# A change to a kernel

A Trainium2 kernel in raw Bass. Each change is traced through the code before it is run; then its result is given, and at the end why.

## The inputs

From the reference program:

~~~python
kernel_name = 'mk_gnn_ffn_d1_gnn_r32_b0f516'
~~~

The reference program's inputs, by name, type and shape:

~~~text
x: float32 [3125, 256]
src: int32 [53125]
dst: int32 [53125]
L0_gnn_Wq: float32 [256, 256]
L0_gnn_bq: float32 [256]
L0_gnn_Wk: float32 [256, 256]
L0_gnn_bk: float32 [256]
L0_gnn_Wv: float32 [256, 256]
L0_gnn_bv: float32 [256]
L0_gnn_Wskip: float32 [256, 256]
L0_gnn_bskip: float32 [256]
L0_gnn_ln1_g: float32 [256]
L0_gnn_ln1_b: float32 [256]
L0_gnn_W1: float32 [256, 1024]
L0_gnn_b1: float32 [1024]
L0_gnn_W2: float32 [1024, 256]
L0_gnn_b2: float32 [256]
L0_gnn_ln2_g: float32 [256]
L0_gnn_ln2_b: float32 [256]
L0_ffn_Wr: float32 [256, 8]
L0_ffn_br: float32 [8]
L0_ffn_W1: float32 [8, 256, 256]
L0_ffn_b1: float32 [8, 256]
L0_ffn_g1: float32 [8, 256]
L0_ffn_be1: float32 [8, 256]
L0_ffn_m1: float32 [8, 256]
L0_ffn_v1: float32 [8, 256]
L0_ffn_W2: float32 [8, 256, 256]
L0_ffn_b2: float32 [8, 256]
L0_ffn_g2: float32 [8, 256]
L0_ffn_be2: float32 [8, 256]
L0_ffn_m2: float32 [8, 256]
L0_ffn_v2: float32 [8, 256]
L0_ffn_Wo: float32 [8, 256, 256]
L0_ffn_bo: float32 [8, 256]
~~~

## The kernel

This version passes the check below. Parts that the changes do not touch are left out, as marked.

~~~python
from contextlib import ExitStack
import concourse.bass as bass
from concourse import mybir
F32 = mybir.dt.float32
BF16 = mybir.dt.bfloat16
F32R = mybir.dt.float32r
I32 = mybir.dt.int32
ALU = mybir.AluOpType
ACT = mybir.ActivationFunctionType
AX = mybir.AxisListType
P = 128
N, HID, E = 3125, 256, 53125
H, D = 4, 64
FF = 4 * HID
NB, BP = 25, 128
# ... lines 16 to 18 left out
KC = HID // P
LT = 2
TL = LT * P
TILES = (E + TL - 1) // TL
TG, TP = 2, TILES // 2
STEPS = TILES + NB - 1
CP = 8
C = STEPS // CP
SG, SP_ = 2, STEPS // 2
# ... lines 28 to 30 left out
R = H * W
HW_ = D + 1
HALFW = H * HW_
KVW = 2 * HALFW
NEG = -1.0e30
FAR = 8192.0
PV_LAG = CP + 6
SUM_LAG = CP + 8
ADD_LAG = SUM_LAG + 1
LATE = STEPS - SUM_LAG + 1
NQ, NA, NO = 4, 2, 4
FC = FF // P
CW = 4 * BP
CH = [3, 4, 4, 4, 4, 3, 3]
NC = len(CH)
NPT = NC * FC
S_LAG = 2
NE = 8
XP = [(0, 4), (4, 12), (12, 20), (20, NB)]
SGRP = [(0, 4), (4, 8), (8, 12), (12, 16), (16, 20), (20, NB)]
KVB = 4
QEARLY = 9
NP = 2 * NE
NJ = NE * NC
LATE_X = {(0, 0): NC - 2, (0, 1): NC - 2, (3, 0): NC - 1, (3, 1): NC - 1}
LATE_R = {2: NC - 2, 5: NC - 1}
NBA = NB - CH[-1] - CH[-2]
BIAS = NC + 2
LG_AT = [g + 2 * (g >= NC - 2) for g in range(NC)]
LG_DONE = (NC, NC + 4)
LN_EPS = 1e-5
BN_EPS = 1e-3
SCALE = float(D) ** -0.5
def held(eng, turn):
    eng.sem_inc(turn, 1)
def project(nc, ctx, io, keep):
    c = ExitStack()
    with c:
        def sb(name, shape, dt=F32):
            return c.enter_context(nc.sbuf_tensor(name, shape, dt))
        def pb(name, shape):
            return c.enter_context(nc.psum_tensor(name, shape, F32))
        def sem(name):
            return ctx.enter_context(nc.semaphore(name))
        kvst = sb("kvst", [BP, KVB, KVW])
        drelb = sb("drelb", [SP_, SG, TL], BF16)
        xs = sb("xs", [BP, NB, HID])
        wkv = sb("wkv", [P, KC, 2 * HID])
        bkv = sb("bkv", [BP, 2 * HID])
        bqf = sb("bqf", [P, 2 * HID])
        st = sb("st", [BP, NB, 6])
        mv = sb("mv", [BP, NB, 2])
        ve = sb("ve", [BP, NB])
        mh = sb("mh", [BP, NB])
        rs = sb("rs", [BP, NB])
        xn = sb("xn", [BP, 4, HID])
        dint = sb("dint", [TP, TG, TL], I32)
        sint = sb("sint", [TP, TG, TL], I32)
        pint = sb("pint", [TP, TG, 1], I32)
        pf = sb("pf", [TP, TG, 1])
        ne = sb("ne", [TP, TG, TL])
        rec = sb("rec", [TP, TG, 3 * TL])
        io25 = sb("io25", [TP, NB], I32)
        io25f = sb("io25f", [TP, NB])
        before = sb("before", [TP, TG, NB])
        ioS = sb("ioS", [NB, STEPS], I32)
        ioSf = sb("ioSf", [NB, STEPS])
        ioG = sb("ioG", [SP_, SG], I32)
        ioGf = sb("ioGf", [SP_, SG])
        first = sb("first", [NB, 1])
        begun = sb("begun", [NB, STEPS])
        bs = sb("bs", [SP_, SG])
        bm = sb("bm", [SP_, SG])
        tidx = sb("tidx", [SP_, SG], I32)
        grec = sb("grec", [SP_, SG, 3 * TL])
        drel = sb("drel", [SP_, SG, TL])
        mins = sb("mins", [SP_, 3, LT, SG])
        n0row = sb("n0row", [1, LT * STEPS + 1])
        pbrow = sb("pbrow", [1, LT * STEPS])
        v1 = sb("v1", [P, LT * STEPS])
# ... lines 111 to 119 stand in the diff
        s_kvo = keep["s_kvo"] = [sem(f"s_kvo{b}") for b in range(KVB)]
        s_drel = keep["s_drel"] = sem("s_drel")
        s_init, s_iota, s_const, s_pad = sem("s_init"), sem("s_iota"), sem("s_const"), sem("s_pad")
        s_st, s_mv, s_ve, s_rs = sem("s_st"), sem("s_mv"), sem("s_ve"), sem("s_rs")
        s_xn, s_tr, s_xt, s_pr, s_row = sem("s_xn"), sem("s_tr"), sem("s_xt"), sem("s_pr"), sem("s_row")
        s_vf, s_vs = sem("s_vf"), sem("s_vs")
        vf, mhv = keep["vf"], keep["mhv"]
        s_ne, s_made, s_before, s_begun = sem("s_ne"), sem("s_made"), sem("s_before"), sem("s_begun")
        s_tabpe, s_tile, s_rel, s_mins = sem("s_tabpe"), sem("s_tile"), sem("s_rel"), sem("s_mins")
        s_srcI, s_dstR, s_edge = sem("s_srcI"), sem("s_dstR"), sem("s_edge")
        ident, iotaF, iotaP, one = keep["ident"], keep["iotaF"], keep["iotaP"], keep["one"]
        ones = keep["ones"]
        acc, wqs, bqs, onesr = keep["acc"], keep["wqs"], keep["bqs"], keep["onesr"]
        x_v = io["x"][0:FULL * BP].rearrange("(t p) d -> p t d", p=BP)
        x_r = io["x"][FULL * BP:N]
        kv_v = io["kv"].rearrange("(t p) d -> p t d", p=BP)
        rec_v = io["rec"].rearrange("(g p) d -> p g d", p=TP)
        drel_v = io["drel"].rearrange("(g p) d -> p g d", p=SP_)
        dst, src = io["dst"], io["src"]
        WHOLE = TP * TL
        LAST = (TILES - 1) * TL
        def by_step(row):
            return row.rearrange("p (s l) -> p l s", l=LT)
        def as_made(ps, n):
            return ps[0:n, 0:LT * STEPS].rearrange("p (l s) -> p l s", l=LT)
        AT_COUNT, AT_TILES, AT_TABLES, AT_ROWS = 4, 6, 15, 17
        AT_RECORDS, AT_FIRSTS, AT_INDEX, AT_RELATIVE, AT_PLACES, AT_ENDS = 2, 5, 7, 13, 16, 18
        block = c.enter_context(nc.Block())
        @block.sync
        def _(sp):
            def piece(k):
                a, b = XP[k]
                sp.dma_start(xs[:, a:min(b, FULL), :], x_v[:, a:min(b, FULL), :]).then_inc(s_x[k], 16)
                if b > FULL:
                    sp.wait_ge(s_pad, 3)
                    sp.dma_start(xs[0:REST, FULL, :], x_r).then_inc(s_x[k], 16)
# ... lines 156 to 174 stand in the diff
                if t == AT_RECORDS:
                    sp.wait_ge(s_made, 3)
                    sp.dma_start(rec_v, rec[:, :, :]).then_inc(s_rec, 16)
                if t == AT_RELATIVE:
                    sp.wait_ge(s_rel, 3)
                    sp.dma_start(drel_v, drelb[:, :, :]).then_inc(s_drel, 16)
        @block.gpsimd
        def _(pool):
            nc.gpsimd.iota(iop[:, :], pattern=[[0, 1]], base=0, channel_multiplier=1).then_inc(s_iota, 1)
            nc.gpsimd.iota(iof[:, :], pattern=[[1, P]], base=0, channel_multiplier=0).then_inc(s_iota, 1)
            nc.gpsimd.memset(dint[:, 1, :], int(FAR)).then_inc(s_init, 1)
            nc.gpsimd.memset(sint[:, 1, :], 0).then_inc(s_init, 1)
            nc.gpsimd.memset(pint[:, :, :], -1).then_inc(s_init, 1)
            nc.gpsimd.memset(mh[:, :], -0.5).then_inc(s_pad, 1)
            nc.gpsimd.memset(kvst[:, :, :], 0.0).then_inc(s_pad, 1)
            nc.gpsimd.memset(xs[:, FULL, :], 0.0).then_inc(s_pad, 1)
            nc.gpsimd.iota(io25[:, :], pattern=[[BP, NB]], base=0, channel_multiplier=0).then_inc(s_iota, 1)
            nc.gpsimd.iota(ioS[:, :], pattern=[[1, STEPS]], base=0, channel_multiplier=0).then_inc(s_iota, 1)
            nc.gpsimd.iota(ioG[:, :], pattern=[[SP_, SG]], base=0, channel_multiplier=1).then_inc(s_iota, 1)
            nc.gpsimd.memset(bqf[:, :], 0.0).then_inc(s_pad, 1)
            nc.gpsimd.memset(keep["b2f"][:, :], 0.0)
            def roots(k):
                a, b = SGRP[k]
                pool.wait_ge(s_mv, b)
                nc.gpsimd.tensor_scalar(ve[:, a:b], mv[:, a:b, 1], LN_EPS, None, ALU.add).then_inc(s_ve, 1)
                pool.wait_ge(s_ve, k + 1)
                nc.gpsimd.tensor_tensor(rs[:, a:b], ve[:, a:b], mh[:, a:b], ALU.pow).then_inc(s_rs, 1)
            pool.wait_ge(s_pad, 1)
            roots(0)
            nc.gpsimd.memset(acc[:, :, HID:HALFW], 0.0)
            roots(1)
            roots(2)
            roots(3)
            pool.wait_ge(s_tile, 2)
            pool.wait_ge(s_rec, 16)
            for g in range(SG):
                nc.gpsimd.indirect_dma_start(
                    out=grec[:, g, :], out_offset=None, in_=io["rec"],
                    in_offset=bass.IndirectOffsetOnAxis(ap=tidx[:, g:g + 1], axis=0)).then_inc(s_grec, 16)
            roots(4)
            roots(5)
            nc.gpsimd.memset(mhv[:, :, :], -0.5).then_inc(s_vs, 1)
            pool.wait_ge(s_vf, 32)
            nc.gpsimd.tensor_scalar(vf[:, :, :], vf[:, :, :], BN_EPS, None, ALU.add).then_inc(s_vs, 1)
            pool.wait_ge(s_vs, 2)
            nc.gpsimd.tensor_tensor(vf[:, :, :], vf[:, :, :], mhv[:, :, :], ALU.pow)
        @block.scalar
# ... lines 222 to 227 stand in the diff
                act.wait_ge(s_tr, t + 1)
                nc.scalar.activation(acc[:, t, 0:HID], psT[t % 2][:, 0:HID], ACT.Copy).then_inc(s_xt, 1)
            for t in range(NB):
                part(t)
                if t == 3:
                    act.dma_start(wqs[:, :, 0:HID], io["L0_gnn_Wq"].rearrange("(k p) n -> p k n", p=P)).then_inc(s_wqs, 16)
                    act.dma_start(wqs[:, :, HID:2 * HID], io["L0_gnn_Wskip"].rearrange("(k p) n -> p k n", p=P)).then_inc(s_wqs, 16)
                    for k, a in enumerate(("v1", "v2")):
                        act.dma_start(vf[:, k, :], io["L0_ffn_" + a].rearrange("e (a b) -> (e a) b", b=16)).then_inc(s_vf, 16)
                    act.wait_ge(s_pad, 4)
                    for r in (0, 32):
                        act.dma_start(bqf[r:r + 1, 0:HID], io["L0_gnn_bq"].partition_broadcast(1)).then_inc(s_bqs, 16)
                        act.dma_start(bqf[r:r + 1, HID:2 * HID], io["L0_gnn_bskip"].partition_broadcast(1)).then_inc(s_bqs, 16)
# ... lines 241 to 247 stand in the diff
                        act.wait_ge(s_tabpe, 4)
# ... lines 249 to 255 stand in the diff
                pe.wait_ge(s_xn, t + 1)
                if t >= 2:
                    pe.wait_ge(s_xt, t - 1)
                for k in range(KC):
                    last = nc.tensor.transpose(psT[t % 2][:, k * P:(k + 1) * P], xn[:, t % 4, k * P:(k + 1) * P], ident[:, :])
# ... lines 261 to 270 stand in the diff
            rows(0)
            pe.wait_ge(s_wkv, 32)
            for t in range(NB):
                if t + 1 < NB:
                    rows(t + 1)
                products(t)
                if t == AT_COUNT:
                    pe.wait_ge(s_before, 1)
                    for g in range(TG):
                        last = nc.tensor.matmul(psX[0][0:NB, 0:1], before[:, g, :], ones[0:TP, 0:1],
                                                start=(g == 0), stop=(g == TG - 1))
                    last.then_inc(s_tabpe, 1)
                if t == AT_TILES:
                    pe.wait_ge(s_begun, 2)
                    for g in range(SG):
                        nc.tensor.matmul(psX[1][0:SP_, g:g + 1], begun[:, g * SP_:(g + 1) * SP_], ones[0:NB, 0:1],
                                         start=True, stop=True)
                    nc.tensor.matmul(psX[2][0:1, 0:STEPS], ones[0:NB, 0:1], begun[:, :], start=True, stop=True).then_inc(s_tabpe, 1)
                if t == AT_TABLES:
                    pe.wait_ge(s_mins, 3 * LT)
                    for k in range(3):
                        for l in range(LT):
                            for g in range(SG):
                                a = drel[:, g, l * P:(l + 1) * P] if k == 1 else grec[:, g, k * TL + l * P:k * TL + (l + 1) * P]
                                at = l * STEPS + g * SP_
# ... lines 296 to 304 stand in the diff
                                last = nc.tensor.matmul(ps[0:1, at:at + SP_], mins[:, k, l, g:g + 1], ident[0:SP_, 0:SP_],
                                                        start=True, stop=True)
                    last.then_inc(s_tabpe, 1)
        @block.vector
        def _(dve):
            dve.wait_ge(s_iota, 2)
            nc.vector.tensor_copy(iotaP[:, :], iop[:, :]).then_inc(s_const, 1)
            nc.vector.tensor_copy(iotaF[:, :], iof[:, :]).then_inc(s_const, 1)
            nc.vector.memset(ones[:, :], 1.0).then_inc(s_const, 1)
            dve.wait_ge(s_const, 3)
            nc.vector.tensor_scalar(ident[:, :], iotaF[:, :], iotaP[:, 0:1], None, ALU.is_equal).then_inc(s_const, 1)
            def stats(t):
                nc.vector.bn_stats(st[:, t, :], xs[:, t, :]).then_inc(s_st, 1)
            def aggregate(t):
                dve.wait_ge(s_st, t + 1)
                nc.vector.bn_aggr(mv[:, t, :], st[:, t, :]).then_inc(s_mv, 1)
            def arrived(t):
                for k, (a, b) in enumerate(XP):
                    if t == a:
                        dve.wait_ge(s_x[k], 32 if b > FULL else 16)
            def norm(t):
                for k, (a, b) in enumerate(SGRP):
                    if t == a:
                        dve.wait_ge(s_rs, k + 1)
                if t >= 4:
                    dve.wait_ge(s_tr, t - 3)
                nc.vector.tensor_scalar(xn[:, t % 4, :], xs[:, t, :], mv[:, t, 0:1], rs[:, t:t + 1],
                                        ALU.subtract, ALU.mult).then_inc(s_xn, 1)
            def rows(t):
                b = t % KVB
# ... lines 335 to 343 stand in the diff
                nc.vector.tensor_copy(rec[:, :, 0:TL], sint[:, :, :]).then_inc(s_made, 1)
                nc.vector.tensor_copy(rec[:, :, TL:2 * TL], dint[:, :, :]).then_inc(s_made, 1)
                nc.vector.tensor_copy(pf[:, :, :], pint[:, :, :]).then_inc(s_ne, 1)
                dve.wait_ge(s_iota, 5)
                nc.vector.tensor_copy(io25f[:, :], io25[:, :]).then_inc(s_const, 1)
                dve.wait_ge(s_made, 2)
                dve.wait_ge(s_ne, 1)
                nc.vector.tensor_tensor(ne[:, :, 1:TL], rec[:, :, TL + 1:2 * TL], rec[:, :, TL:2 * TL - 1], ALU.not_equal).then_inc(s_ne, 1)
                nc.vector.tensor_tensor(ne[:, :, 0:1], rec[:, :, TL:TL + 1], pf[:, :, :], ALU.not_equal).then_inc(s_ne, 1)
                dve.wait_ge(s_const, 5)
                nc.vector.tensor_tensor(before[:, :, :], io25f[:, :].unsqueeze(1).broadcast_to([TP, TG, NB]),
                                        rec[:, :, 2 * TL - 1:2 * TL].broadcast_to([TP, TG, NB]), ALU.is_gt).then_inc(s_before, 1)
                dve.wait_ge(s_ne, 3)
                nc.vector.tensor_scalar(rec[:, :, 2 * TL:3 * TL], ne[:, :, :], NEG, None, ALU.mult).then_inc(s_made, 1)
                nc.vector.tensor_copy(ioSf[:, :], ioS[:, :]).then_inc(s_const, 1)
                nc.vector.tensor_copy(ioGf[:, :], ioG[:, :]).then_inc(s_const, 1)
            def firsts():
                dve.wait_ge(s_tabpe, 1)
                dve.wait_ge(s_const, 7)
                nc.vector.tensor_tensor(first[:, :], psX[0][0:NB, 0:1], iotaP[0:NB, :], ALU.add).then_inc(s_begun, 1)
                dve.wait_ge(s_begun, 1)
                nc.vector.tensor_scalar(begun[:, :], ioSf[:, :], first[:, 0:1], None, ALU.is_ge).then_inc(s_begun, 1)
            def tiles():
                dve.wait_ge(s_tabpe, 2)
                nc.vector.tensor_scalar(bs[:, :], psX[1][0:SP_, 0:SG], -1.0, None, ALU.add).then_inc(s_tile, 1)
                nc.vector.tensor_scalar(keep["brow"][:, :], psX[2][0:1, 0:STEPS], -1.0, None, ALU.add)
                dve.wait_ge(s_tile, 1)
                nc.vector.tensor_tensor(tidx[:, :], ioGf[:, :], bs[:, :], ALU.subtract).then_inc(s_tile, 1)
                nc.vector.tensor_scalar(bm[:, :], bs[:, :], -float(BP), None, ALU.mult).then_inc(s_tile, 1)
                nc.vector.memset(n0row[:, :], NEG)
                nc.vector.memset(one[:, :], 1.0)
            def query_rows():
                dve.wait_ge(s_wqs, 32)
                for k in range(KC):
                    a = HID + k * P
                    nc.vector.tensor_tensor(wqs[:, k, a:a + P], wqs[:, k, a:a + P], ident[:, :], ALU.add)
                dve.wait_ge(s_bqs, 64)
                nc.vector.tensor_copy(bqs[:, :], bqf[:, :]).then_inc(s_const, 1)
                nc.vector.tensor_copy(onesr[:, :], ones[:, 0:1].broadcast_to([P, P]))
                dve.wait_ge(s_const, 8)
                nc.vector.tensor_tensor(bqs[32:33, :], bqf[32:33, :], bqs[32:33, :], ALU.subtract)
            def relative():
                dve.wait_ge(s_grec, 16 * SG)
                dve.wait_ge(s_tile, 3)
                for g in range(SG):
                    nc.vector.tensor_scalar(drel[:, g, :], grec[:, g, TL:2 * TL], bm[:, g:g + 1], None, ALU.add).then_inc(s_rel, 1)
                for l in range(LT):
                    at = 2 * TL + l * P
                    nc.vector.tensor_reduce(mins[:, 0, l, :], grec[:, :, at:at + P], AX.X, ALU.min).then_inc(s_mins, 1)
                    nc.vector.tensor_reduce(mins[:, 1, l, :], grec[:, :, at + 1:at + P], AX.X, ALU.min).then_inc(s_mins, 1)
                    nc.vector.tensor_copy(mins[:, 2, l, :], grec[:, :, at]).then_inc(s_mins, 1)
                dve.wait_ge(s_rel, 2)
                nc.vector.tensor_copy(drelb[:, :, :], drel[:, :, :]).then_inc(s_rel, 1)
                nc.vector.memset(keep["fwd"][:, :, :, 0:1], NEG).then_inc(s_edge, 1)
                nc.vector.memset(keep["bwd"][:, :, :, 0:1], NEG).then_inc(s_edge, 1)
            def places():
                dve.wait_ge(s_tabpe, 3)
                nc.vector.tensor_copy(by_step(keep["dstR"][:, :]), as_made(psX[1], P)).then_inc(s_dstR, 1)
                nc.vector.tensor_scalar(by_step(v1[:, :]), as_made(psX[1], P), 0.0, NEG, ALU.is_lt, ALU.mult).then_inc(s_dstR, 1)
                nc.vector.tensor_scalar(by_step(v2[:, :]), as_made(psX[1], P), BP - 1.0, NEG, ALU.is_gt, ALU.mult).then_inc(s_dstR, 1)
            def ends():
                dve.wait_ge(s_tabpe, 4)
                dve.wait_ge(s_edge, 2)
                nc.vector.tensor_copy(by_step(n0row[:, 0:LT * STEPS]), as_made(psX[1], 1)).then_inc(s_edge, 1)
                nc.vector.tensor_copy(by_step(pbrow[:, :]), as_made(psX[0], 1)).then_inc(s_edge, 1)
                dve.wait_ge(s_dstR, 3)
                nc.vector.tensor_tensor(keep["valN"][:, :], v1[:, :], v2[:, :], ALU.add)
            nxt = n0row[:, 1:LT * STEPS + 1].rearrange("p (c w) -> p c w", w=W)
            pasts = pbrow[:, :].rearrange("p (c w) -> p c w", w=W)
            def backward(h):
                if h == 0:
                    dve.wait_ge(s_edge, 4)
                    nc.vector.tensor_copy(keep["nxt"][:, :, :], nxt)
                nc.vector.tensor_tensor(keep["bwd"][:, :, h, 1:W + 1], pasts[:, :, ::-1], nxt[:, :, ::-1], ALU.add)
            arrived(0)
            for t in range(4):
# ... lines 420 to 438 stand in the diff
                for p, work in ((AT_RECORDS, records), (AT_FIRSTS, firsts), (AT_INDEX, tiles), (9, query_rows), (AT_RELATIVE, relative),
                                (AT_PLACES, places), (AT_ENDS, ends)):
                    if t == p:
                        work()
                if AT_ENDS < t <= AT_ENDS + H:
                    backward(t - AT_ENDS - 1)
(V_ALPHA, V_F1, V_CARRY, V_INH, V_CIN, V_F2, V_B1, V_BACK, V_IV, V_FD, V_FMIN, V_OH0, V_NEXT, V_BIN, V_G,
 V_DIFF, V_FAC) = range(1, 18)
NV = 17
(T_IN, T_TAIL, T_CARRY, T_HEAD, T_IV, T_OUT, T_FAC) = range(1, 8)
NT = 7
def attend(nc, ctx, io, keep):
    c = ExitStack()
    with c:
        def sb(name, shape, dt=F32):
            return c.enter_context(nc.sbuf_tensor(name, shape, dt))
        def pb(name, shape):
            return c.enter_context(nc.psum_tensor(name, shape, F32))
        def sem(name):
            return ctx.enter_context(nc.semaphore(name))
        ident, iotaF, iotaP, one = keep["ident"], keep["iotaF"], keep["iotaP"], keep["one"]
        q3, acc, brow = keep["q3"], keep["acc"], keep["brow"]
        wqs, bqs, onesr = keep["wqs"], keep["bqs"], keep["onesr"]
        s_kvo, s_drel = keep["s_kvo"], keep["s_drel"]
        dstR, valN = keep["dstR"], keep["valN"]
        ring = sb("ring", [P, W, CR + 1, HALFW])
        idx = sb("idx", [P, 2, W], I32)
        stc = sb("stc", [P, 2, H, W])
        ohT = [sb(f"ohT{b}", [BP, W * P], BF16) for b in range(2)]
        noh = sb("noh", [BP, CR])
        oh = sb("oh", [P, NO, LT, BP])
        oh0 = sb("oh0", [1, BP])
        prod = sb("prod", [P, 2, LT * HID])
        alpha = sb("alpha", [P, 2, H, W])
        alm = sb("alm", [P, H, W])
        dif = sb("dif", [P, H, W])
        nrow = sb("nrow", [R, P])
        F1 = sb("F1", [R, P])
        F2 = sb("F2", [R, P])
        B1 = sb("B1", [R, P])
        Gm = sb("Gm", [R, P])
        cin = sb("cin", [R, 1])
        bin_ = sb("bin_", [R, 1])
        carry = sb("carry", [1, H, W + 1])
        back = sb("back", [1, H, W + 1])
        iv = sb("iv", [1, H, W])
        inh = sb("inh", [1, H, W])
        fd = sb("fd", [1, H])
        fm = sb("fm", [1, H])
        fx = sb("fx", [1, H])
        fac = sb("fac", [BP, H])
        qst = sb("qst", [BP, 2, 2 * HID])
        psQ = [pb(f"psQ{b}", [P, 512]) for b in range(NQ)]
        psA = [pb(f"psA{b}", [P, 512]) for b in range(NA)]
        psM = pb("psM", [P, 512])
        psR = pb("psR", [P, 512])
        tails = psR[0:1, 0:H * (W + 1)].rearrange("p (h w) -> p h w", h=H)
        heads = psR[0:1, 256:256 + H * (W + 1)].rearrange("p (h w) -> p h w", h=H)
        GM = 264
        s_set = sem("s_set")
        s_idx, s_stc = sem("s_idx"), sem("s_stc")
        s_kv = [sem(f"s_kv{k}") for k in range(CP)]
        s_bc = [sem(f"s_bc{b}") for b in range(2)]
        s_oht, s_noh = sem("s_oht"), sem("s_noh")
        s_qe, s_prod, s_alpha = sem("s_qe"), sem("s_prod"), sem("s_alpha")
        s_mv, s_mp = sem("s_maxv"), sem("s_maxp")
        s_nrow, s_exp, s_fx, s_resc = sem("s_nrow"), sem("s_exp"), sem("s_fx"), sem("s_rescaled")
        s_pvd = sem("s_pv_dve")
        s_pv, s_oh, s_ohp, s_agg, s_acc = sem("s_pv"), sem("s_oh"), sem("s_oh_pool"), sem("s_agg"), sem("s_acc")
        s_qp, s_qhi, s_qr1, s_qmid, s_qlo = sem("s_qp"), sem("s_qhi"), sem("s_qr1"), sem("s_qmid"), sem("s_qlo")
        s_qres, s_zero = sem("s_qres"), sem("s_zero")
        s_reso = [sem(f"s_reso{b}") for b in range(2)]
        s_w1, s_row, s_hvd, s_res = sem("t_w1"), sem("t_row"), sem("t_hvd"), sem("t_res")
        keep.update(s_w1=s_w1, s_row=s_row, s_hvd=s_hvd, s_res=s_res)
        res_v = io["res"].rearrange("(t p) d -> p t d", p=BP)
        drel_row = io["drel"].rearrange("s l -> (s l)")
        block = c.enter_context(nc.Block())
        def walk(at):
            for place in range(STEPS + ADD_LAG):
                at(place // RING, place % RING, place < RING)
        def live(i, j, fresh, lag=0):
            return 0 <= RING * i + j - lag < STEPS
        def staged(i, j, fresh):
            return live(i, j - j % CP, fresh, CP)
        def onehot(b, k):
            if b < STEPS - NO:
                return oh[:, b % RING % NO, k, :]
            n = b - (STEPS - NO)
            return prod[:, n // 2, (n % 2) * LT * BP + k * BP:(n % 2) * LT * BP + (k + 1) * BP]
        def shared(i, j):
            return RING * i + j >= STEPS
        @block.sync
        def _(sp):
# ... lines 532 to 555 left out
            for n, a in (("g1b", "ln1_g"), ("be1", "ln1_b")):
                sp.dma_start(keep[n][:, :], io["L0_gnn_" + a].partition_broadcast(BP)).then_inc(s_row, 16)
            sp.dma_start(keep["b2f"][0:2, :], io["L0_gnn_b2"].partition_broadcast(2)).then_inc(s_row, 16)
            sp.dma_start(keep["b1r"][:, :], io["L0_gnn_b1"].rearrange("(c p) -> c p", p=P)).then_inc(s_row, 16)
            sp.dma_start(io["roots"].rearrange("l (q b) -> q l b", b=16), keep["vf"][:, :, :]).then_inc(s_hvd, 16)
            for cc in range(CR, C):
# ... lines 562 to 565 left out
        def _(pool):
# ... lines 567 to 587 left out
            for b in range(LATE, STEPS):
                if b < STEPS - NO:
                    pool.wait_ge(s_agg, b - NO + 1)
                else:
                    pool.wait_ge(s_alpha, STEPS)
# ... lines 593 to 597 left out
        def _(act):
            def project_out(t):
# ... lines 600 to 603 left out
                nc.scalar.activation(qst[:, t % 2, :], psA[t % NA][:, :], ACT.Copy).then_inc(s_qres, 1)
                act.wait_ge(s_qres, t + 1)
                nc.scalar.activation(q3[:, 0, t, :], qst[:, t % 2, 0:HID], ACT.Copy).then_inc(s_qhi, 1)
                nc.scalar.activation(acc[:, t, 0:HID].rearrange("p (k n) -> p k n", k=KC),
                                     iotaF[:, :].unsqueeze(1).broadcast_to([P, KC, P]), ACT.Copy, scale=0.0).then_inc(s_zero, 1)
                act.wait_ge(s_qr1, t + 1)
                nc.scalar.activation(q3[:, 1, t, :], qst[:, t % 2, 0:HID], ACT.Copy).then_inc(s_qmid, 1)
            def places(cc, par, fresh):
                if not fresh:
                    act.wait_ge(s_kv[CP - 1], 16 * LT * (cc - 1))
                nc.scalar.activation(idx[:, par, :], keep["srcI"][:, bass.ds(W * cc, W)], ACT.Copy).then_inc(s_idx, 1)
            def starts(m, par):
                nc.scalar.activation(stc[:, par, :, :], keep["startN"][:, bass.ds(W * m, W)].unsqueeze(1).broadcast_to([P, H, W]),
                                     ACT.Copy).then_inc(s_stc, 1)
# ... lines 618 to 620 left out
            def at(i, j, fresh):
# ... lines 622 to 627 left out
                if staged(i, j, fresh):
                    if jj == 0:
                        starts(m, (j // CP - 1) % 2)
                        act.wait_ge(s_mp, NT * m + T_IN)
                        nc.scalar.activation(nrow[:, 0:P], psM[0:R, P:2 * P], ACT.Copy).then_inc(s_nrow, 1)
# ... lines 633 to 638 left out
                if live(i, j, fresh, PV_LAG):
# ... lines 640 to 642 left out
                    for k in range(LT if shared(i, j) is False else 1):
                        for h in range(H):
                            row = ring[:, LT * (sj % CP) + k, sj // CP, h * HW_:(h + 1) * HW_]
                            last = nc.scalar.activation(row[:, 0:D], row[:, 0:D], ACT.Copy, scale=row[:, D:HW_])
# ... lines 647 to 649 left out
        def _(pe):
# ... lines 651 to 666 left out
            def rest(i, j, fresh):
# ... lines 668 to 670 left out
                if live(i, j, fresh, SUM_LAG):
# ... lines 672 to 674 left out
                    if b >= STEPS - PV_LAG:
                        pe.wait_ge(s_pvd, b - (STEPS - PV_LAG) + 1)
# ... lines 677 to 684 left out
                    for k in range(LT):
                        last = nc.tensor.matmul(psA[sj % NA][0:BP, 0:HALFW], onehot(b, k),
# ... lines 687 to 697 left out
                if jj == 2:
                    pe.wait_ge(s_mv, NV * m + V_INH)
                    nc.tensor.matmul(psR[0:R, 128:129], inh[:, :, :].rearrange("p h w -> p (h w)"), one[0:1, 0:1],
# ... lines 701 to 704 left out
                if jj == 4:
                    pe.wait_ge(s_mv, NV * m + V_FD)
                    nc.tensor.matmul(psR[0:R, 384:385], iv[:, :, :].rearrange("p h w -> p (h w)"), one[0:1, 0:1],
# ... lines 708 to 715 left out
            def project(t):
                if t >= NA:
                    pe.wait_ge(s_qres, t - NA + 1)
                for k in range(KC):
                    nc.tensor.matmul(psA[t % NA][:, :], acc[:, t, k * P:(k + 1) * P], wqs[:, k, :], start=(k == 0), stop=False)
# ... lines 721 to 734 left out
        def _(dve):
# ... lines 736 to 825 left out
            def at(i, j, fresh):
# ... lines 827 to 861 left out
                if live(i, j, fresh, ADD_LAG):
# ... lines 863 to 868 left out
                    row = acc[:, bass.ds(blk, 1), :].rearrange("p a d -> p (a d)")
                    nc.vector.tensor_tensor(row, row, psA[sj % NA][0:BP, 0:HALFW], ALU.add).then_inc(s_acc, 1)
# ... lines 871 to 881 left out
                if (j - ADD_LAG + 1) % CP == 0 and live(i, j, fresh, ADD_LAG - 1):
# ... lines 883 to 890 left out
                    row = acc[:, bass.ds(blk, 1), :].rearrange("p a (h e) -> p (a h) e", h=H)
                    nc.vector.tensor_tensor(row, row, fac[:, :].unsqueeze(2).broadcast_to([BP, H, HW_]), ALU.mult).then_inc(s_resc, 1)
            walk(at)
def tail(nc, ctx, io, keep):
    c = ExitStack()
    with c:
        def sb(name, shape, dt=F32):
            return c.enter_context(nc.sbuf_tensor(name, shape, dt))
        def pb(name, shape):
            return c.enter_context(nc.psum_tensor(name, shape, F32))
        def sem(name):
            return ctx.enter_context(nc.semaphore(name))
        ident, iotaF, iotaP, acc, scT = keep["ident"], keep["iotaF"], keep["iotaP"], keep["acc"], keep["scT"]
# ... lines 904 to 950 left out
        psF = [pb(f"psF{b}", [P, 512]) for b in range(4)]
        psT = pb("psT2", [P, 512])
        psO = [pb(f"psO{b}", [P, 512]) for b in range(3)]
        s_w1, s_row, s_hvd, s_res = keep["s_w1"], keep["s_row"], keep["s_hvd"], keep["s_res"]
# ... lines 955 to 1021 left out
        def _(sp):
# ... lines 1023 to 1064 left out
            for g in range(NC):
                sp.wait_ge(s_ob, o_at["L3", NJ - NC + g, len(banks(g)) - 1] + 1)
                full = size(g) - (1 if g == NC - 1 else 0)
                sp.dma_start(out_f[:, first(g):first(g) + full, :], acc[:, first(g):first(g) + full, 0:HID]).then_inc(s_out, 16)
                if g == NC - 1:
                    sp.dma_start(out_r, acc[0:REST, NB - 1, 0:HID]).then_inc(s_out, 16)
# ... lines 1071 to 1140 left out
        def _(act):
            def columns(kind, g, k):
# ... lines 1143 to 1146 left out
                nc.scalar.activation(tf[:, n % 2, 0:cols(g)], psT[:, 0:cols(g)], ACT.Copy)
                high = hTh[:, g % 2, k, 0:cols(g)] if kind == "T" else xh[:, k, tokens(g)]
                nc.scalar.activation(high, psT[:, 0:cols(g)], ACT.Copy).then_inc(s_th, 1)
            def plain(g):
# ... lines 1151 to 1153 left out
                for u in range(size(g)):
                    last = nc.scalar.activation(xn2[:, u, :], acc[:, first(g) + u, 0:HID], ACT.Identity, bias=nm[:, u:u + 1],
# ... lines 1156 to 1163 left out
            def gelu(p):
# ... lines 1165 to 1169 left out
                ps = psF[p % 4][:, 0:cols(g)]
                nc.scalar.activation(gf[:, p % 4, 0:cols(g)], ps, ACT.Gelu, bias=b1c[:, m:m + 1])
                nc.scalar.activation(gTh[:, p % 4, 0:cols(g)], ps, ACT.Gelu, bias=b1c[:, m:m + 1]).then_inc(s_ev, 1)
            def hidden(layer, i):
                e, g = i // NC, i % NC
                for m in range(KC):
# ... lines 1176 to 1178 left out
                    ps = psF[n % 4][:, 0:cols(g)]
                    col = KC * e + m
                    bias, scale = scT[:, 2 * layer - 1, col:col + 1], scT[:, 2 * layer - 2, col:col + 1]
                    nc.scalar.activation(gf[:, n % 4, 0:cols(g)], ps, ACT.Relu, bias=bias, scale=scale).then_inc(s_ev, 1)
            def weight_high(e, l):
                n = 4 + 3 * e + l
                act.wait_ge(s_we[n % 4], 16 * (n // 4 + 1))
                nc.scalar.activation(half(e, l, 0), we[:, n % 4, :].rearrange("p (k n) -> p k n", k=KC), ACT.Copy).then_inc(s_wh, 1)
# ... lines 1187 to 1189 left out
            def w1_high(q):
                nc.scalar.activation(w1h[:, q // 2, (q % 2) * CW:(q % 2 + 1) * CW], gf[:, q, :], ACT.Copy).then_inc(s_wh, 1)
# ... lines 1192 to 1196 left out
            for q in range(4):
                act.wait_ge(s_we[q], 16)
                nc.scalar.activation(w2h[:, 2 * q:2 * q + 2, :], we[:, q, :].rearrange("p (m n) -> p m n", m=2), ACT.Copy).then_inc(s_wh, 1)
# ... lines 1200 to 1233 left out
        def _(pe):
# ... lines 1235 to 1251 left out
            def columns(kind, g, k):
                bank_free((kind, g, k))
                pe.wait_ge(s_h if kind == "T" else s_xn, g + 1)
                src = acc[:, blocks(g), :] if kind == "T" else xn2
                for u in range(size(g)):
                    last = nc.tensor.transpose(psT[:, u * BP:(u + 1) * BP], src[:, u, k * P:(k + 1) * P], ident[0:BP, 0:BP])
# ... lines 1258 to 1277 left out
            def hidden_first(p):
                g, m = p // FC, p % FC
                ps = product_free(p)
# ... lines 1281 to 1286 left out
                for k in range(KC):
                    nc.tensor.matmul(ps[:, 0:cols(g)], w1l[:, k, at], x0[:, k, :], start=(k == 0), stop=False)
                    nc.tensor.matmul(ps[:, 0:cols(g)], w1h[:, k, at], x1[:, k, :], start=False, stop=False)
                for k in range(KC):
                    last = nc.tensor.matmul(ps[:, 0:cols(g)], w1h[:, k, at], x0[:, k, :], start=False, stop=(k == KC - 1))
                last.then_inc(s_ff, 1)
            def hidden_second(p):
# ... lines 1294 to 1299 left out
                for b, pair in enumerate(banks(g)):
                    ps = psO[o_at["S", g, b] % 3]
                    if m == 0:
                        output_free(("S", g, b))
                        nc.tensor.matmul(ps[:, 0:len(pair) * HID], ones2[:, :], b2s[:, 0:len(pair), :].rearrange("q u d -> q (u d)"),
                                         start=True, stop=False)
                    for u in pair:
                        out = ps[:, (u % 2) * HID:(u % 2 + 1) * HID]
# ... lines 1308 to 1312 left out
            def layer(l, i):
# ... lines 1314 to 1324 left out
                for m in range(KC):
                    ps = product_free(f_at[f"L{l}", i, m])[:, 0:cols(g)]
                    at = slice(m * P, (m + 1) * P)
                    for k in range(KC):
                        nc.tensor.matmul(ps, lo[:, k, at], x0[:, k, :], start=(k == 0), stop=False)
                        nc.tensor.matmul(ps, hi[:, k, at], x1[:, k, :], start=False, stop=False)
                    for k in range(KC):
                        last = nc.tensor.matmul(ps, hi[:, k, at], x0[:, k, :], start=False, stop=(k == KC - 1))
                    last.then_inc(s_ff, 1)
            def third(i):
# ... lines 1335 to 1339 left out
                for b, pair in enumerate(banks(g)):
                    ps = output_free(("L3", i, b))
                    for u in pair:
                        out = ps[:, (u % 2) * HID:(u % 2 + 1) * HID]
# ... lines 1344 to 1350 left out
            def biases(g):
                pe.wait_ge(s_pd, td_at["wT", g] + 1)
                for b, pair in enumerate(banks(g)):
                    ps = output_free(("bias", g, b))
                    for u in pair:
                        out = ps[:, (u % 2) * HID:(u % 2 + 1) * HID]
# ... lines 1357 to 1369 left out
            pe.wait_ge(s_row, 64)
# ... lines 1371 to 1411 left out
        def _(dve):
            def rows(t, n):
                return t[:, :].unsqueeze(1).broadcast_to([BP, n, HID])
            def x1(t):
                return acc[:, t, 0:HID]
            def values(g):
# ... lines 1418 to 1420 left out
                nc.vector.tensor_tensor(
                    y[:, 0:n, :].rearrange("p t (h d) -> p (t h) d", h=H),
                    acc[:, blocks(g), :].rearrange("p t (h e) -> p (t h) e", h=H)[:, :, 0:D],
# ... lines 1424 to 1438 left out
                if g == 0:
                    dve.wait_ge(s_row, 64)
# ... lines 1441 to 1564 left out
            def denominators(a, b, done):
                ends = acc[:, a:b, :].rearrange("p t (h e) -> p t h e", h=H)[:, :, :, D]
# ... lines 1567 to 1660 left out
def build(nc, io):
    io = dict(io)
    io["kv"] = nc.dram_tensor("kv_rows", [NPAD, KVW], F32, kind="Internal").ap()
    io["roots"] = nc.dram_tensor("variance_roots", [2, NE * HID], F32, kind="Internal").ap()
    io["res"] = nc.dram_tensor("residual", [NPAD, HID], F32, kind="Internal").ap()
    io["rec"] = nc.dram_tensor("tile_records", [TILES, 3 * TL], F32, kind="Internal").ap()
    io["drel"] = nc.dram_tensor("step_destinations", [STEPS, TL], BF16, kind="Internal").ap()
    with ExitStack() as ctx:
        keep = {}
        def sb(stack, name, shape, dt=F32):
            keep[name] = stack.enter_context(nc.sbuf_tensor("k_" + name, shape, dt))
# ... lines 1672 to 1674 left out
        sb(ctx, "one", [1, 1])
# ... lines 1676 to 1684 left out
        with ExitStack() as summed:
            sb(summed, "acc", [BP, NB, HALFW])
            with ExitStack() as graph:
# ... lines 1688 to 1691 left out
                sb(graph, "brow", [1, STEPS], I32)
                sb(graph, "srcI", [P, LT * STEPS], I32)
                for n in ("dstR", "startN", "valN"):
                    sb(graph, n, [P, LT * STEPS])
                for n in ("fwd", "bwd"):
                    sb(graph, n, [1, C, H, W + 1], BF16)
                sb(graph, "nxt", [1, C, W], BF16)
# ... lines 1699 to 1701 left out
_INS = ["x", "src", "dst"] + ["L0_gnn_" + n for n in (
    "Wq", "bq", "Wk", "bk", "Wv", "bv", "Wskip", "bskip", "ln1_g", "ln1_b", "W1", "b1", "W2", "b2", "ln2_g", "ln2_b")] + [
    "L0_ffn_" + n for n in ("Wr", "br", "W1", "b1", "g1", "be1", "m1", "v1", "W2", "b2", "g2", "be2", "m2", "v2", "Wo", "bo")]
def kernel(**inputs):
# ... lines 1706 to 1711 left out
    for name in _INS:
        a = _np.ascontiguousarray(inputs[name])
        arrays[f"in_{name}"] = a
        io[name] = nc.dram_tensor(f"in_{name}", a.shape, _mybir.dt.from_np(a.dtype), kind="ExternalInput").ap()
    io["out"] = nc.dram_tensor("out_0", (N, HID), _mybir.dt.float32, kind="ExternalOutput").ap()
# ... lines 1717 to 1719 left out
~~~

## The check

Each version is built for the chip and then run in the instruction-level simulator with its race detector on. The run must end, and the outputs must be finite and agree with the reference within bounds. A version can fail by a data race, a semaphore race, a deadlock, NaN or inf, wrong values, a read of memory that it has not written, or a refusal by the build. The simulator fills memory that was never written with NaN and refuses most reads of bytes that still belong to an earlier tile.

## Change 1, to the kernel above

~~~diff
--- before.py
+++ after.py
@@ -111,9 +111,9 @@
         v2 = sb("v2", [P, LT * STEPS])
         iop = sb("iop", [P, 1], I32)
         iof = sb("iof", [P, P], I32)
-        psKV = [pb(f"psKV{b}", [P, 512]) for b in range(2)]
+        psKV = [pb(f"psKV{b}", [P, 512]) for b in range(3)]
         psT = [pb(f"psT{b}", [P, 512]) for b in range(2)]
-        psX = [pb(f"psX{b}", [P, 512]) for b in range(4)]
+        psX = [pb(f"psX{b}", [P, 512]) for b in range(3)]
         s_x = [sem(f"s_x{k}") for k in range(len(XP))]
         s_wkv, s_bkv, s_wqs, s_bqs = sem("s_wkv"), sem("s_bkv"), sem("s_wqs"), sem("s_bqs")
         s_ed, s_rec, s_grec = sem("s_ed"), sem("s_rec"), sem("s_grec")
@@ -156,19 +156,7 @@
             def store(t):
                 sp.wait_ge(s_row, t + 1)
                 sp.dma_start(kv_v[:, t, :], kvst[:, t % KVB, :]).then_inc(s_kvo[t % KVB], 16)
-            piece(0)
-            piece(1)
-            sp.wait_ge(s_init, 3)
-            for t, a in ((dint, dst), (sint, src)):
-                sp.dma_start(t[:, 0, :], a[0:WHOLE].rearrange("(p l) -> p l", l=TL)).then_inc(s_ed, 16)
-                sp.dma_start(t[0:TP - 1, 1, :], a[WHOLE:LAST].rearrange("(p l) -> p l", l=TL)).then_inc(s_ed, 16)
-                sp.dma_start(t[TP - 1:TP, 1, 0:E - LAST], a[LAST:E].rearrange("(p l) -> p l", p=1)).then_inc(s_ed, 16)
-            lasts = dst[0:LAST].rearrange("(t l) -> t l", l=TL)[:, TL - 1:TL]
-            with nc.allow_non_contiguous_dma(reason="one word per edge tile"):
-                sp.dma_start(pint[1:TP, 0, :], lasts[0:TP - 1, :]).then_inc(s_ed, 16)
-                for g in range(1, TG):
-                    sp.dma_start(pint[0:TP, g, :], lasts[g * TP - 1:(g + 1) * TP - 1, :]).then_inc(s_ed, 16)
-            for k in range(2, len(XP)):
+            for k in range(len(XP)):
                 piece(k)
             for t in range(NB):
                 store(t)
@@ -222,6 +210,16 @@
         def _(act):
             act.dma_start(wkv[:, :, 0:HID], io["L0_gnn_Wk"].rearrange("(k p) n -> p k n", p=P)).then_inc(s_wkv, 16)
             act.dma_start(wkv[:, :, HID:2 * HID], io["L0_gnn_Wv"].rearrange("(k p) n -> p k n", p=P)).then_inc(s_wkv, 16)
+            act.wait_ge(s_init, 3)
+            for t, a in ((dint, dst), (sint, src)):
+                act.dma_start(t[:, 0, :], a[0:WHOLE].rearrange("(p l) -> p l", l=TL)).then_inc(s_ed, 16)
+                act.dma_start(t[0:TP - 1, 1, :], a[WHOLE:LAST].rearrange("(p l) -> p l", l=TL)).then_inc(s_ed, 16)
+                act.dma_start(t[TP - 1:TP, 1, 0:E - LAST], a[LAST:E].rearrange("(p l) -> p l", p=1)).then_inc(s_ed, 16)
+            lasts = dst[0:LAST].rearrange("(t l) -> t l", l=TL)[:, TL - 1:TL]
+            with nc.allow_non_contiguous_dma(reason="one word per edge tile"):
+                act.dma_start(pint[1:TP, 0, :], lasts[0:TP - 1, :]).then_inc(s_ed, 16)
+                for g in range(1, TG):
+                    act.dma_start(pint[0:TP, g, :], lasts[g * TP - 1:(g + 1) * TP - 1, :]).then_inc(s_ed, 16)
             act.dma_start(bkv[:, 0:HID], io["L0_gnn_bk"].partition_broadcast(BP)).then_inc(s_bkv, 16)
             act.dma_start(bkv[:, HID:2 * HID], io["L0_gnn_bv"].partition_broadcast(BP)).then_inc(s_bkv, 16)
             def part(t):
@@ -241,7 +239,7 @@
                 if t == AT_PLACES:
                     act.wait_ge(s_tabpe, 3)
                     nc.scalar.activation(by_step(keep["srcI"][:, :]), as_made(psX[0], P), ACT.Copy).then_inc(s_srcI, 1)
-                    nc.scalar.activation(by_step(keep["startN"][:, :]), as_made(psX[2], P), ACT.Copy)
+                    nc.scalar.activation(by_step(keep["startN"][:, :]), as_made(psX[2], P), ACT.Copy).then_inc(s_srcI, 1)
                 if AT_ENDS < t <= AT_ENDS + H:
                     h = t - AT_ENDS - 1
                     if h == 0:
@@ -249,7 +247,7 @@
                         act.wait_ge(s_edge, 1)
                     for l in range(LT):
                         nc.scalar.activation(keep["fwd"][:, :, h, 1 + l:W + 1:LT],
-                                             psX[3][0:1, l * STEPS:(l + 1) * STEPS].rearrange("p (c j) -> p c j", c=C), ACT.Copy)
+                                             psX[2][0:1, l * STEPS:(l + 1) * STEPS].rearrange("p (c j) -> p c j", c=C), ACT.Copy)
         @block.tensor
         def _(pe):
             def rows(t):
@@ -261,10 +259,10 @@
                 last.then_inc(s_tr, 1)
             def products(t):
                 pe.wait_ge(s_xt, t + 1)
-                if t >= 2:
-                    pe.wait_ge(s_row, t - 1)
+                if t >= 3:
+                    pe.wait_ge(s_row, t - 2)
                 for k in range(KC):
-                    last = nc.tensor.matmul(psKV[t % 2][:, :], acc[:, t, k * P:(k + 1) * P], wkv[:, k, :],
+                    last = nc.tensor.matmul(psKV[t % 3][:, :], acc[:, t, k * P:(k + 1) * P], wkv[:, k, :],
                                             start=(k == 0), stop=(k == KC - 1))
                 last.then_inc(s_pr, 1)
             pe.wait_ge(s_const, 4)
@@ -296,9 +294,9 @@
                                 last = nc.tensor.transpose(psX[k][:, at:at + SP_], a, ident[0:SP_, 0:SP_])
                     last.then_inc(s_tabpe, 1)
                 if t == AT_ROWS:
-                    pe.wait_ge(s_srcI, 1)
+                    pe.wait_ge(s_srcI, 2)
                     pe.wait_ge(s_dstR, 3)
-                    for k, ps in ((0, psX[3]), (1, psX[0]), (2, psX[1])):
+                    for k, ps in ((0, psX[2]), (1, psX[0]), (2, psX[1])):
                         for l in range(LT):
                             for g in range(SG):
                                 at = l * STEPS + g * SP_
@@ -335,9 +333,9 @@
                 dve.wait_ge(s_pr, t + 1)
                 if t >= KVB:
                     dve.wait_ge(s_kvo[b], 16 * (t // KVB))
-                nc.vector.tensor_tensor(kvst[:, b, HALFW:HALFW + HID], psKV[t % 2][:, 0:HID], bkv[:, 0:HID], ALU.add)
+                nc.vector.tensor_tensor(kvst[:, b, HALFW:HALFW + HID], psKV[t % 3][:, 0:HID], bkv[:, 0:HID], ALU.add)
                 nc.vector.tensor_tensor(kvst[:, b, 0:HALFW].rearrange("p (h e) -> p h e", h=H)[:, :, 0:D],
-                                        psKV[t % 2][:, HID:2 * HID].rearrange("p (h d) -> p h d", h=H),
+                                        psKV[t % 3][:, HID:2 * HID].rearrange("p (h d) -> p h d", h=H),
                                         bkv[:, HID:2 * HID].rearrange("p (h d) -> p h d", h=H), ALU.add).then_inc(s_row, 1)
             def records():
                 dve.wait_ge(s_ed, 128)
@@ -420,19 +418,19 @@
                 stats(t)
             for t in range(4):
                 aggregate(t)
-            norm(0)
-            norm(1)
+            for t in range(3):
+                norm(t)
             dve.wait_ge(s_bkv, 32)
             dve.wait_ge(s_pad, 2)
             for t in range(NB):
                 early = [4, 5, 6, 7] if t == 0 else [t + 7] if t + 7 < NB else []
-                if t + 2 < 4:
-                    norm(t + 2)
+                if t + 3 < 4:
+                    norm(t + 3)
                 for n in early:
                     arrived(n)
                     stats(n)
-                if 4 <= t + 2 < NB:
-                    norm(t + 2)
+                if 4 <= t + 3 < NB:
+                    norm(t + 3)
                 for n in early:
                     aggregate(n)
                 rows(t)
~~~

### Trace

1. Hunks in order.
 - PSUM tensors: `psKV` grows from 2 to 3 banks and `psX` shrinks from 4 to 3. With `psT` at 2, the total moves from 8 to 8.
 - SP: the edge loads into `dint`, `sint` and `pint` (semaphore `s_ed`) leave the queue, and all four `piece(k)` calls come first.
 - ACT: the same edge loads are placed after the two `wkv` loads, behind `act.wait_ge(s_init, 3)`.
 - ACT at `AT_PLACES`: the `startN` copy from `psX[2]` now increments `s_srcI`.
 - ACT `fwd` copies read `psX[2]` instead of `psX[3]`.
 - PE `products`: bank `t % 3`, wait `s_row >= t - 2` from t = 3.
 - PE at `AT_ROWS`: waits `s_srcI` 2 and writes `psX[2]` in place of `psX[3]`.
 - DVE `rows`: reads `psKV[t % 3]`.
 - DVE main loop: `norm` runs three blocks ahead instead of two, on `xn`, `s_xn`, `s_rs`, `s_tr`.

2. PSUM space. Each tensor is [128, 512] fp32, 2 KiB per partition, one bank. 3 + 2 + 3 = 8 banks, and the Trainium skill's PSUM page gives 8 banks. It fits exactly.

3. Edge loads on ACT. `s_init` is raised by three Pool memsets (`dint[:, 1, :]`, `sint[:, 1, :]`, `pint`), which stand before any Pool wait. Could ACT wait for ever? No: only two iotas precede them. The count: 3 loads for each of two tensors is 6, plus `pint[1:TP, 0, :]` and one for g = 1, is 8. 8 × 16 = 128, which matches `dve.wait_ge(s_ed, 128)`. The loads cover disjoint bytes, and the memset bytes they overwrite are covered by the `s_init` wait. SP's `piece(3)` waits `s_pad` 3, which Pool raises unconditionally with `mh`, `kvst` and `xs`.

4. `psKV` rotation. t = 3 writes bank 0, last read by `rows(0)`; the wait is `s_row >= 1`, raised by the second add of `rows(0)`. t = 12 writes bank 0 after `s_row >= 10`, so `rows(9)` is done. t = 24 writes bank 0 after `s_row >= 22`, so `rows(21)` is done. `rows(t)` waits `s_pr >= t + 1` and reads `t % 3`, the bank just produced. The rotation is consistent.

5. `psX[2]` reuse. TILES = ceil(53125 / 256) = 208, STEPS = 208 + 24 = 232, and LT * STEPS = 464 columns, within 512. Three generations live in this bank:
 - At t = 6 the PE writes row 0. DVE `tiles` at t = 7 reads it into `brow`. At t = 15 the PE waits `s_mins >= 6`, raised in `relative` at DVE t = 13, after `brow`.
 - At t = 15 the transposes fill it; ACT at t = 16 waits `s_tabpe` 3 and copies to `startN`, taking `s_srcI` to 2.
 - At t = 17 the PE waits `s_srcI` 2, then overwrites row 0. ACT at t = 19 reads after `act.wait_ge(s_tabpe, 4)`.
 Does 2 on `s_srcI` have one meaning? Both increments come from ACT, whose queue the Trainium skill calls strict FIFO, and 2 is their total. Does the PE wait close a cycle? ACT at t = 16 needs `s_tr` 17, given by PE `rows(16)` in PE trip 15, and `s_tabpe` 3 from the same trip. No cycle here.

6. `xn` slots with the longer lead. `norm(n)` writes slot `n % 4` and, from n = 4, waits `s_tr >= n - 3`. For n = 4, in DVE trip 1, `s_tr >= 1` means the transposes of block 0 are complete. For n = 24, in trip 21, `s_tr >= 21` covers block 20, the previous user. Can the PE supply it? `rows(20)` is in PE trip 19, after `products(18)`, which needs `s_row >= 16`; DVE has by then passed `rows(20)`. The slot reuse and this wait are sound on their own.

7. The other wait inside `norm`: `if t == a: dve.wait_ge(s_rs, k + 1)`. Each `s_rs` increment comes from Pool's `roots(k)`, which begins with `pool.wait_ge(s_mv, b)`. `s_mv` is raised only by `aggregate` on DVE. Does the earlier call still find enough aggregates behind it? The groups are (0,4), (4,8), (8,12), (12,16), (16,20), (20,25). The loop order is stats of the early block, then `norm(t + 3)`, then `aggregate` of the early block.
 - Prologue: four aggregates, `s_mv` = 4; `norm(0)`, `norm(1)`, `norm(2)` need `s_rs` 1, which needs 4. Served.
 - Trip 0: `norm(3)`, then aggregates 4 to 7, `s_mv` = 8.
 - Trip 1: `norm(4)` needs `s_rs` 2, `s_mv` 8. Served, with none to spare. Then `aggregate(8)`, 9.
 - Trip 5: `norm(8)` needs 12. Trip 4 ended with `aggregate(11)`, 12. Served.
 - Trip 9: `norm(12)` needs 16; trip 8 ended with `aggregate(15)`, 16. Served.
 - Trip 13: `norm(16)` needs 20; trip 12 ended with `aggregate(19)`, 20. Served. Pool must also have passed `s_tile` 2 (DVE trip 7) and `s_rec` 16 (SP after `store(2)`), both earlier.
 - Trip 17: `norm(20)` waits `s_rs >= 6`. `roots(5)` waits `s_mv >= 25`, since its group has five blocks. Trip 16 ended with `aggregate(23)`, so `s_mv` = 24.

8. Following trip 17. `early` is [24], since 17 + 7 = 24 < 25. DVE runs `arrived(24)` and `stats(24)`, and then `4 <= 20 < 25` calls `norm(20)`. `aggregate(24)`, the only source of the 25th `s_mv` increment, stands after that call in the same DVE stream. DVE waits for Pool's sixth `s_rs`; Pool waits for DVE's 25th `s_mv`. Neither can move.
 With the former lead of two, `norm(20)` ran in trip 18, after trip 17's `aggregate(24)`, with exactly 25. The constant agrees: the slack was a single trip, and the last group's extra block uses it up.

9. Could something else advance `s_mv` or `s_rs`? `roots` is called once per k, 0 to 5, so 6 is reached only by `roots(5)`, and ACT and PE increment neither. The PE then stops at `rows(20)` on `s_xn >= 21`, and SP stops at `store(17)` on `s_row >= 18`.

10. Weighing. The bank swap, the rotation and the moved loads close on printed waits. The circular wait depends only on program order and counts, so it occurs on every schedule, in the project phase before any output is written. No race or bad read was found on the way to trip 17. The forecast is a deadlock between DVE's `norm(20)` and Pool's `roots(5)`.

Verdict before the run: it deadlocks (chance of passing: 2 in 100).

### Result

The version deadlocked.

~~~text
DeadlockException: Deadlock detected!
simulate(): machine quiescent with 21 timeline(s) still parked — deadlock:
  core 0 I-158: parked on SemWait { wait: SyncWait { sync_type: semaphore, id: 121, ant_name: Some("s_mv"), wait_mode: sem_ge_imm, wait_value: Some(25), wait_reg: None }, receive_overhead_ns: 35 }
  core 0 I-238: parked on SemWait { wait: SyncWait { sync_type: semaphore, id: 125, ant_name: Some("s_tr"), wait_mode: sem_ge_imm, wait_value: Some(21), wait_reg: None }, receive_overhead_ns: 8 }
[cut]
~~~

## Trying a fix

Steps 7 and 8 found this fault. I-158, parked on `s_mv` at 25, fits Pool's `roots(5)`; I-238, on `s_tr` at 21, is likely ACT's `part(20)`. The message is cut. Block 24's aggregate must precede `norm(20)`; reordering the trip keeps the three-block lead.

~~~diff
--- before.py
+++ after.py
@@ -430,8 +430,8 @@
                     arrived(n)
                     stats(n)
+                for n in early:
+                    aggregate(n)
                 if 4 <= t + 3 < NB:
                     norm(t + 3)
-                for n in early:
-                    aggregate(n)
                 rows(t)
                 for p, work in ((AT_RECORDS, records), (AT_FIRSTS, firsts), (AT_INDEX, tiles), (9, query_rows), (AT_RELATIVE, relative),
~~~

In trip 17 `aggregate(24)` now raises `s_mv` to 25 before `norm(20)` waits for `s_rs` 6, so `roots(5)` can run. Earlier groups gain one aggregate of slack, and `aggregate` waits only on the preceding `stats`. No count or space total changes. The `psX[2]` handover at trips 17 and 19, which the deadlock hid, is the main remaining risk; its printed waits close, so a pass is likely. Chance of passing: 92 in 100.

The patched version passed the check.

The run confirms that the cycle is gone; the patched version was not run on a chip. The patch cures the fault and keeps the lead of three. From trip 1 on, each `norm(t + 3)` with an early block now follows its `aggregate`, though only trip 17 needs it. "must precede `norm(20)`" is too strong: splitting the last `SGRP` group at 24, with a call of `roots(6)`, would by the counts also mend it (not run). The try is wrong that the deadlock hid the `psX[2]` handover at trips 17 and 19. The PE passes trip 17 before it stops at `rows(20)`, and ACT passes its first `fwd` read, in trip 19, before it parks in `part(20)`; only the `fwd` reads of trips 20 to 22 were not reached. No run tested the other hunks alone.

## Why change 1 failed

The rule comes from the code: an in-order stream cannot reach an increment that stands behind its own wait for it. Before the change the lead of two put the last group's first `norm` one trip later, behind the last aggregate. The cycle lies in program order and real semaphore waits, so a chip would hang too (not run).

The trace in hindsight. The forecast was right. Steps 7 and 8 decided it, and the parked wait agrees with their count; the wait on `s_tr` fits step 9, where the PE stops at `rows(20)`. The pass of the patched version settles, for the check only, the doubts of steps 2 to 6: the three-bank `psKV`, the reused `psX[2]`, the moved edge loads and the `xn` slots. Of those hunks the patch changes only the order of `norm` and `aggregate` in the DVE loop.

To carry over. When a consumer step is moved earlier in a software-pipelined loop, recount, for every group boundary including the larger last group, how many increments of the helper engine's input semaphore stand before the call that waits on the helper.
